# A change to a kernel

A Trainium2 kernel in raw Bass. Each change is traced through the code before it is run; then its result is given, and at the end why.

## The inputs

The reference program's inputs, by name, type and shape:

~~~text
x: float32 [128, 128, 128]
adj: float32 [128, 128]
L0_gnn_Wg0: float32 [128, 128]
L0_gnn_bg0: float32 [128]
L0_gnn_Wg1: float32 [128, 128]
L0_gnn_bg1: float32 [128]
L0_gnn_Wih: float32 [4, 512, 128]
L0_gnn_Whh: float32 [4, 512, 128]
L0_gnn_bih: float32 [4, 512]
L0_gnn_bhh: float32 [4, 512]
L1_gnn_W: float32 [128, 384]
L2_gnn_W1: float32 [256, 128]
L2_gnn_b1: float32 [256]
L2_gnn_g1: float32 [256]
L2_gnn_be1: float32 [256]
L2_gnn_W2: float32 [128, 256]
L2_gnn_b2: float32 [128]
L2_gnn_g2: float32 [128]
L2_gnn_be2: float32 [128]
L3_gnn_W: float32 [3, 128, 128]
L3_gnn_bias: float32 [128]
~~~

## The kernel

This version passes the check below. Parts that the changes do not touch are left out, as marked.

~~~python
from contextlib import ExitStack
import concourse.bass as bass
from concourse import mybir
ALU = mybir.AluOpType
ACT = mybir.ActivationFunctionType
AX = mybir.AxisListType
F32 = mybir.dt.float32
F32R = mybir.dt.float32r
BF16 = mybir.dt.bfloat16
P = 128
EPS = 1e-5
MASKED = -1e30
LANES = 3
LB = 8
LC = LB * P
HALF = LC // 2
GB = 4
GC = GB * P
HEADS = 4
DH = P // HEADS
SKIPS = 4
I, F, G, O = range(4)
# ... lines 23 to 161 left out
def wait_if(eng, sem, value):
    if not (isinstance(value, int) and value <= 0):
        eng.wait_ge(sem, value)
def gnn_stack(nc, x_sbd, adj, adjT, Wg0, bg0, Wg1, bg1, WihT, WhhT, bih, bhh, Wqkv, W1T, b1, g1, be1,
              W2T, b2, g2, be2, W3, bias3, out_tbd):
    B = x_sbd.shape[1]
    UNITS = B // LB
    GROUPS = B // GB
# ... lines 170 to 178 left out
    def cycles(order, do):
        for at, (what, n, unit) in enumerate(order):
            do(at, what, n, unit, unit % LANES, unit // LANES)
    def groups(eng, order, do, pairs=2):
        for head in range(2 * pairs):
            for what, part, late in order:
                if head >= late:
                    do(what, part, head - late, (head - late) % 2)
        with eng.Fori(pairs, GROUPS // 2) as i:
            for head in range(2):
                for what, part, late in order:
                    do(what, part, i * 2 + (head - late), (head - late) % 2)
        for head in range(GROUPS, GROUPS + max(late for _, _, late in order)):
            for what, part, late in order:
                if late > head - GROUPS:
                    do(what, part, head - late, (head - late) % 2)
    def late_groups(eng, order, do):
        def head_of(head, at):
            for what, part, late in order:
                if not isinstance(head, int) or 0 <= head - late < GROUPS:
                    do(what, part, head - late, (at - late) % 4)
        warm = 8
        for head in range(warm):
            head_of(head, head)
        with eng.Fori(warm // 4, GROUPS // 4) as i:
            for at in range(4):
                head_of(i * 4 + at, at)
        for head in range(GROUPS, GROUPS + max(late for _, _, late in order)):
            head_of(head, head)
    ctx = ExitStack()
    with ctx:
        def sb(name, cols, dt=F32):
            return ctx.enter_context(nc.sbuf_tensor(name, [P, cols], dt))
        def sem(name):
            return ctx.enter_context(nc.semaphore(name))
        def lane_sems(name):
            return [sem(f"{name}_{s}") for s in range(LANES)]
        banks = ctx.enter_context(nc.psum_tensor("banks", [P, 8, 512], F32))
        xs_all = sb("x_all", B * P)
        consts = sb("consts", 1024)
        mask = sb("mask", GC, BF16)
        ident_bf = sb("ident_bf", P, BF16)
        HOME = {("aggregate", 0): 4, ("attend", 0): 7, ("attend", 1): 7, ("attend", 2): 7, ("attend", 3): 7,
                ("back", 0): 7, ("first", 0): 5, ("first", 1): 4, ("keys", 0): 5, ("probT", 0): 4, ("probT", 1): 6,
                ("probT", 2): 7, ("probT", 3): 4, ("queries", 0): 6, ("turn", 0): 6, ("values", 0): 5}
        def home(what, part=0):
            return banks[:, HOME[(what, part)], :]
        class Area:
            def __init__(self, whole, at=0):
                self.whole, self.at = whole, at
            def take(self, cols):
                self.at += cols
                assert self.at <= self.whole.shape[1], (self.at, self.whole.shape)
                return self.whole[:, self.at - cols:self.at]
        def pair(pool, cols):
            return (pool.take(cols), pool.take(cols))
        def cut(hl, a, b):
# ... lines 236 to 242 stand in the diff
        bn_cols = c.take(16)
        bn_work = c.take(32)
        small = [c.take(6 * LB + 6 * LB) for _ in range(LANES)]
        maxes = c.take(GB * HEADS)
        shift_cols = c.take(2 * GB)
        hat_work = c.take(8)
        ones_sq = c.take(P)
        wqkv = sb("wqkv", 3 * P)[:, :]
        early = ExitStack()
        r = Area(early.enter_context(nc.sbuf_tensor("early_rounded", [P, LANES * 4 * LC + 2 * (7 * 4 + 3) * P + 4 * P],
                                                    F32R)))
        order = list(range(1, LANES)) + [0]
        mid_h = {lane: (pair(r, LC), pair(r, LC)) for lane in order}
        mid_r = [mid_h[lane][0] for lane in range(LANES)]
        h_r = [mid_h[lane][1] for lane in range(LANES)]
# ... lines 258 to 263 left out
        f = Area(early.enter_context(nc.sbuf_tensor("early_scratch", [P, LANES * 9 * HALF], F32)))
        x_in = [f.take(LC) for _ in range(LANES)]
        h_f = [f.take(LC) for _ in range(LANES)]
        gate_all = [f.take(4 * HALF) for _ in range(LANES)]
        gate_f = [[g[:, j * HALF:(j + 1) * HALF] for j in range(4)] for g in gate_all]
        cell_f = [f.take(HALF) for _ in range(LANES)]
        hs_f = [g[O] for g in gate_f]
        w = Area(xs_all)
# ... lines 272 to 279 left out
            ("gcn", 1, 0), ("gcn", 1, 1), ("gcn", 2, 0), ("gcn", 3, 0), ("gcn", 2, 1), ("gcn", 3, 1), ("gates",
            1, 0)))}
        def chunk(n):
            name, (hi, lo), k = CHUNKS[n]
            cols = slice(k * G4, (k + 1) * G4)
            return raw[name][:, cols], hi[:, cols], lo[:, cols]
# ... lines 286 to 296 stand in the diff
        agg_r = [pair(kept_r, GC) for _ in range(2)]
        mid = ExitStack()
        fm = Area(mid.enter_context(nc.sbuf_tensor("attention_scratch", [P, 18 * GC], F32)))
        xg, xT_f = fm.take(GC), fm.take(GC)
        q_f, k_f = fm.take(GC), fm.take(GC)
        prob = [fm.take(2 * HEADS * P) for _ in range(2)]
        probT = [fm.take(HEADS * P) for _ in range(GB)]
        vals = [fm.take(GB * HEADS * DH) for _ in range(2)]
        attT = fm.take(GC)
        rden, sums = fm.take(GB * HEADS), [fm.take(GB * HEADS) for _ in range(2)]
# ... lines 307 to 317 stand in the diff
        late_small = f3.take(2 * 12 * 2 * GB)
        x2_away = nc.dram_tensor("x2_away", [P, B, P], F32, kind="Internal").ap()
        weights_in, lstm_weights_in, lstm_weights_lo = sem("weights_in"), sem("lstm_weights_in"), sem("lstm_weights_lo")
        mask_in, lstm_weights_hi = sem("mask_in"), sem("lstm_weights_hi")
        late_weights_in = sem("late_weights_in")
        ident_zero, ident_one = sem("ident_zero"), sem("ident_one")
# ... lines 324 to 347 left out
        def each_batch(ap):
            return ap.unsqueeze(1).broadcast_to([P, LB // 2, P])
        def f32(ap):
            return ap.bitcast(F32)
        def by_batch(ap, n):
            return ap.rearrange("q (b t) -> q b t", b=n)
# ... lines 354 to 381 left out
        def ln_cols(s, nb):
            t = small[s]
            st = t[:, 0:6 * nb].rearrange("q (b k) -> q b k", k=6)
            rest = [t[:, 6 * LB + j * LB:6 * LB + j * LB + nb] for j in range(6)]
            return st, rest
        def ln_statistics(dve, y, s, nb, work, base, done, negate=False):
# ... lines 388 to 393 left out
            nc.vector.scalar_tensor_tensor(out=m2, in0=st[:, :, 2], scalar=P * EPS, in1=st[:, :, 5],
                                           op0=ALU.add, op1=ALU.add).then_inc(work, 1)
            dve.wait_ge(work, base + 2)
            nc.vector.scalar_tensor_tensor(out=q, in0=d, scalar=0.25, in1=d, op0=ALU.mult, op1=ALU.mult)
            nc.vector.scalar_tensor_tensor(out=mean, in0=d, scalar=-0.5 if negate else 0.5, in1=st[:, :, 4],
                                           op0=ALU.mult, op1=ALU.subtract if negate else ALU.add).then_inc(work, 1)
            dve.wait_ge(work, base + 3)
            nc.vector.scalar_tensor_tensor(out=var, in0=m2, scalar=1.0 / P, in1=q,
                                           op0=ALU.mult, op1=ALU.add).then_inc(done, 1)
        def ln_moments(pool, s, nb, work, base, done):
# ... lines 404 to 406 left out
            nc.gpsimd.tensor_tensor(m2, st[:, :, 2], st[:, :, 5], ALU.add).then_inc(work, 1)
            pool.wait_ge(work, base + 2)
            nc.gpsimd.tensor_tensor(half, d, minus_half[:, 0:nb], ALU.mult)
            nc.gpsimd.tensor_scalar(m2, m2, 1.0 / P, EPS, ALU.mult, ALU.add).then_inc(work, 1)
            pool.wait_ge(work, base + 3)
            nc.gpsimd.tensor_tensor(q, half, half, ALU.mult)
            nc.gpsimd.tensor_tensor(mean, half, st[:, :, 4], ALU.subtract).then_inc(work, 1)
            pool.wait_ge(work, base + 4)
            nc.gpsimd.tensor_tensor(var, m2, q, ALU.add).then_inc(done, 1)
# ... lines 416 to 423 left out
        def ln_apply(dst, y, s, nb):
            _, (_, _, _, mean, _, rstd) = ln_cols(s, nb)
            for b in range(nb):
                ins = nc.vector.tensor_scalar(dst[:, b * P:(b + 1) * P], y[:, b * P:(b + 1) * P],
                                              mean[:, b:b + 1], rstd[:, b:b + 1], ALU.subtract, ALU.mult)
# ... lines 429 to 448 left out
        agg_sums, agg_kept, agg_hi, agg_lo = (sem("agg_sums"),
                                                            sem("agg_kept"), sem("agg_hi"), sem("agg_lo"))
        w1_sums, bn1_done = sem("w1_sums"), sem("bn1_done")
        bn_work_done, bn_var, bn_rstd = sem("bn_work_done"), sem("bn_var"), sem("bn_rstd")
        aggb_hi, aggb_lo, w1b_sums, hid_kept = sem("aggb_hi"), sem("aggb_lo"), sem("w1b_sums"), sem("hid_kept")
# ... lines 454 to 461 stand in the diff
        def heads_of(ap):
            return ap.rearrange("q (h b j) -> q h b j", h=HEADS, b=GB // 2)
        def xcols(g, n=GC):
            if isinstance(g, int):
                return xs_all[:, g * n:(g + 1) * n]
# ... lines 467 to 471 left out
        def _(sp):
            def load(dst, src, sem=weights_in):
                sp.dma_start(dst, src).then_inc(sem, 16)
# ... lines 475 to 485 left out
            load(raw["bg0"], bg0.unsqueeze(0).broadcast_to([P, P]))
            load(raw["bg1"], bg1.unsqueeze(0).broadcast_to([P, P]))
            ORDER = order_of(SP_ORDER)
            def do(at_event, what, n, unit, lane, rr):
                if what == "load":
                    wait_if(sp, norm_work[lane], rr * 5 - 3)
                    sp.dma_start(by_batch(x_in[lane], LB), x_sbd[:, batches_of(unit), :])\
                      .then_inc(x_loaded[lane], 16)
                    weights_behind(unit)
            cycles(ORDER, do)
            for lane in range(1, LANES):
# ... lines 497 to 503 stand in the diff
                sp.dma_start(bn_cols[:, 6 + j:7 + j], v.unsqueeze(1)).then_inc(late_weights_in, 16)
            def rows(g):
                return slice(g * GB, g * GB + GB) if isinstance(g, int) else bass.ds(g * GB, GB)
            def put_away(g):
                sp.wait_ge(x2_kept, g + 1)
                sp.dma_start(x2_away[:, rows(g), :], by_batch(x2_f, GB)).then_inc(x2_stored, 16)
            put_away(0)
            with sp.Fori(1, GROUPS) as g:
                put_away(g)
            def fetch(g, u):
                if isinstance(g, int) and g == 0:
                    sp.wait_ge(x2_stored, 16 * GROUPS)
                    sp.wait_ge(bn1_done, 2 * GROUPS)
                wait_if(sp, y3_made, g - 1)
                sp.dma_start(by_batch(x2_back[u], GB), x2_away[:, rows(g), :]).then_inc(x2_loaded[u], 16)
            def put(g, u):
                sp.wait_ge(out_ready, g + 1)
                sp.dma_start(out_tbd[:, rows(g), :], by_batch(o_f[u], GB)).then_inc(out_stored[u], 16)
            for g in range(6):
                fetch(g, g % 2)
            with sp.Fori(0, GROUPS // 2 - 3) as i:
# ... lines 525 to 527 left out
            for g in range(GROUPS - 6, GROUPS):
                put(g, g % 2)
            for u in range(2):
                sp.wait_ge(out_stored[u], 16 * (GROUPS // 2))
        LATE = 5 + 1 + 6
        @block.gpsimd
        def _(pool):
            nc.gpsimd.memset(ident, 0.0).then_inc(ident_zero, 1)
# ... lines 536 to 540 left out
            nc.gpsimd.affine_select(out=ident, in_=ident, compare_op=ALU.not_equal, fill=1.0, base=0,
# ... lines 542 to 547 left out
            def do(at_event, what, n, unit, lane, rr):
# ... lines 549 to 555 left out
            cycles(ORDER[:-1], do)
            do_unit = do
            def last_unit():
                cycles(ORDER[-1:], do_unit)
            def mix_masks():
                pool.wait_ge(late_weights_in, 16 * LATE)
# ... lines 562 to 564 left out
            def do(what, part, g, place):
                if what == "copy":
                    if isinstance(g, int) and g == 0:
                        pool.wait_ge(x1_kept[0], 1)
                        for lane in range(LANES):
                            pool.wait_ge(gate_sums[lane], units_of(lane) * NGATE)
                    if isinstance(g, int) and g == 2:
                        for lane in range(LANES):
# ... lines 573 to 575 left out
                    if isinstance(g, int) and g == 0:
                        last_unit()
                        mix_masks()
                    if isinstance(g, int) and g == 2:
                        prepare()
                    if isinstance(g, int) and g == 3:
                        split_late_weights()
                if what == "padd":
                    pool.wait_ge(y_made, g + 1)
                    nc.gpsimd.tensor_tensor(y_f, y_f, xcols(g), ALU.add).then_inc(y_sums, 1)
                if what == "rstd":
# ... lines 587 to 591 left out
                    nc.gpsimd.tensor_tensor(shift_cols[:, 0:GB], mean, rstd, ALU.mult).then_inc(shift2, 1)
            def prepare():
                pool.wait_ge(hat_work_done, 4)
                nc.gpsimd.tensor_tensor(hat_work[:, 5:6], hat_work[:, 4:5], minus_half[:, 0:1], ALU.pow)\
                  .then_inc(hat_pow, 1)
            def split_late_weights():
                for n, (name, (hi, lo)) in enumerate(splits2):
                    pool.wait_ge(late_hi, n + 1)
                    nc.gpsimd.tensor_tensor(lo, raw2[name], f32(hi), ALU.subtract).then_inc(late_lo, 1)
            groups(pool, [("copy", 0, 0), ("rstd", 0, 4), ("padd", 0, 3)], do, pairs=4)
# ... lines 602 to 607 left out
            def do(what, part, g, place):
                pool.wait_ge(late_var, g + 1)
                wait_if(pool, out_ready, g - 5)
                wait_if(pool, x3_kept, min(g - 1, GROUPS) if isinstance(g, int) else g - 1)
                _, _, _, mean, var, rstd = late_cols(place % 2)
                lo = GB if isinstance(g, int) and g >= GROUPS else 0
                hi = GB if isinstance(g, int) and g < 4 else 2 * GB
                nc.gpsimd.tensor_tensor(rstd[:, lo:hi], var[:, lo:hi], minus_half[:, lo:hi], ALU.pow)\
                  .then_inc(late_rstd, 1)
                pool.wait_ge(late_rstd, g + 1)
                if hi == GB:
                    nc.gpsimd.memset(shift_cols[:, (place % 2) * GB:(place % 2) * GB + GB], 0.0).then_inc(shift4, 1)
# ... lines 620 to 630 stand in the diff
        def _(act):
            def copy(dst, src):
                return nc.scalar.activation(dst, src, ACT.Copy)
            act.wait_ge(weights_in, 16 * NCONV)
            for name, (hi, _) in splits:
                copy(hi, raw[name]).then_inc(weights_hi, 1)
            act.wait_ge(rows_zero, 1)
            for row in (0, 32, 64):
                copy(bias0_rows[row:row + 1, :], raw["bg0"][row:row + 1, :]).then_inc(rows_hi, 1)
            copy(bias1_rows, raw["bg1"]).then_inc(rows_hi, 1)
            act.wait_ge(rowsum_product, 1)
            copy(rowsum_rows, bank(0, 3)[:, 0:P]).then_inc(rows_hi, 1)
            def weights_high(n):
                act.wait_ge(lstm_weights_in, 16 * NLSTM)
                whole, hi, _ = chunk(n)
                copy(hi, whole).then_inc(lstm_weights_hi, 1)
            ORDER = order_of(ACT_ORDER)
            def do(at_event, what, n, unit, lane, rr):
                if what == "split":
                    act.wait_ge(x_loaded[lane], rr * 16 + 16)
                    copy(x_r[lane][0], x_in[lane]).then_inc(x_hi[lane], 1)
                if what == "gcn":
                    for half in range(2):
# ... lines 654 to 656 left out
                        sums = bank(bank_set(what, n, unit), (0, 2, 0, 2)[n] + half)
                        if n == 0 or n == 2:
                            copy(mid_r[lane][0][:, cols], sums).then_inc(gcn_hi[lane], 1)
                        elif n == 1:
                            nc.scalar.activation(h_r[lane][0][:, cols], sums, ACT.Relu).then_inc(gcn_hi[lane], 1)
                        else:
                            nc.scalar.activation(time_major(h_r[lane][0][:, cols]), turned(sums), ACT.Relu)\
                              .then_inc(gcn_hi[lane], 1)
                if what == "gates":
# ... lines 666 to 671 left out
                    for j, gate in enumerate(step[4]):
                        act.wait_ge(gate_sums[lane], rr * NGATE + gate_at[n] + j + 1)
                        at = (step[0] - 1) * 4 + gate
                        nc.scalar.activation(gate_f[lane][gate][:, 0:cols],
                                             bank(bank_set("lstm", n, unit), gate)[:, 0:cols],
                                             ACT.Tanh if gate == G else ACT.Sigmoid,
                                             bias=lstm_bias[:, at:at + 1]).then_inc(gates_open[lane], 1)
# ... lines 679 to 683 left out
            def with_weights(at_event, what, n, unit, lane, rr):
                do(at_event, what, n, unit, lane, rr)
# ... lines 686 to 688 left out
            def do(what, part, g, place):
                if what == "turned":
# ... lines 691 to 694 left out
                    copy(xT_f, home("turn")).then_inc(xT_kept, 1)
                    if isinstance(g, int) and g == 3:
                        act.wait_ge(late_weights_in, 16 * LATE)
                        for name, (hi, _) in splits2:
                            copy(hi, raw2[name]).then_inc(late_hi, 1)
                if what == "keys":
                    act.wait_ge(k_sums, g + 1)
                    wait_if(act, scores, g)
                    copy(k_f, home("keys")).then_inc(k_kept, 1)
# ... lines 704 to 707 left out
                if what == "values":
                    act.wait_ge(v_sums, g + 1)
                    wait_if(act, attended, (g - 1) * GB)
                    copy(vals[place], home("values")).then_inc(v_kept, 1)
# ... lines 712 to 714 left out
                if what == "probT":
                    act.wait_ge(prob_turned, g * GB + part + 1)
                    wait_if(act, attended, (g - 1) * GB + part + 1)
                    copy(probT[part], home("probT", part)).then_inc(probT_kept, 1)
                if what == "att":
                    act.wait_ge(attended, g * GB + GB)
                    wait_if(act, att_turned, g)
                    copy(attT, home("attend", 0)).then_inc(att_kept, 1)
                if what == "norm":
# ... lines 724 to 727 left out
                    for b in range(GB):
                        ins = nc.scalar.activation(x2_f[:, b * P:(b + 1) * P], y_f[:, b * P:(b + 1) * P], ACT.Identity,
                                                   bias=shift_cols[:, b:b + 1], scale=rstd[:, b:b + 1])
                    ins.then_inc(x2_kept, 1)
                if what == "aggregated":
                    act.wait_ge(agg_sums, g + 1)
                    wait_if(act, w1_sums, (g - 1) * 2)
                    copy(agg_r[place][0], home("aggregate")).then_inc(agg_hi, 1)
                    copy(xcols(g), home("aggregate")).then_inc(agg_kept, 1)
            groups(act, [("probT", 3, 3), ("norm", 0, 4), ("queries", 0, 1), ("att", 0, 3), ("exp", 0, 2),
            ("turned", 0, 0), ("values", 0, 1), ("probT", 0, 2), ("probT", 1, 2), ("exp", 1, 2),
            ("aggregated", 0, 4), ("probT", 2, 2), ("keys", 0, 0)], do, pairs=4)
            act.wait_ge(bn_work_done, 6)
            def hidden(i, u):
                g = i * 2 + u
                for m in range(2):
                    act.wait_ge(w1b_sums, g * 2 + m + 1)
                    wait_if(act, w2_sums, g - 1)
                    nc.scalar.activation(hid_f[u][m], banks[:, 2 * u + m, :], ACT.Relu, bias=bn_work[:, 14 + m:15 + m],
                                         scale=bn_work[:, 10 + m:11 + m]).then_inc(hid_kept, 1)
            def second_sums(i, u):
                g = i * 2 + u
                act.wait_ge(w2_sums, g + 1)
                copy(xcols(g), banks[:, 4 + u, :]).then_inc(z_kept, 1)
# ... lines 752 to 758 left out
            with act.Fori(1, GROUPS // 2 - 1) as i:
                hidden_pair(i)
            hidden(GROUPS // 2 - 1, 1)
            second_sums(GROUPS // 2 - 1, 0)
            second_sums(GROUPS // 2 - 1, 1)
            act.wait_ge(bn_work_done, 11)
            def do(what, part, g, place):
                if what == "scaled":
# ... lines 767 to 781 stand in the diff
                    _, _, _, _, _, rstd = late_cols(place % 2)
                    for b in range(GB):
                        at = (place % 2) * GB + b
                        ins = nc.scalar.activation(o_f[place % 2][:, b * P:(b + 1) * P],
# ... lines 786 to 793 stand in the diff
                dve.wait_ge(rows_zero, 2)
                for row in (0, 32):
                    nc.vector.memset(f32(ones_rows[row:row + 1, :]), 1.0).then_inc(rows_made, 1)
                dve.wait_ge(rows_hi, 5)
                for row, rows, whole in ((64, bias0_rows, raw["bg0"]), (32, bias1_rows, raw["bg1"]),
                                         (32, rowsum_rows, bank(0, 3)[:, 0:P])):
                    nc.vector.tensor_tensor(rows[row:row + 1, :], whole[row:row + 1, :], f32(rows[row:row + 1, :]),
                                            ALU.subtract).then_inc(rows_made, 1)
            def gate_bias():
                dve.wait_ge(lstm_weights_in, 16 * NLSTM)
                nc.vector.tensor_tensor(lstm_bias, bias_parts[:, 0:4 * SKIPS], bias_parts[:, 4 * SKIPS:8 * SKIPS],
                                        ALU.add).then_inc(consts_made, 1)
            def mask_parts():
                dve.wait_ge(mask_in, 16 * 2)
                dve.wait_ge(ident_one, 1)
                nc.vector.tensor_copy(ident_bf[:, :], ident)
                for b in range(GB):
                    nc.vector.tensor_scalar(mask[:, b * P:(b + 1) * P], raw["adj"], 0.0, MASKED,
                                            ALU.is_equal, ALU.mult)
            def weights_low(n):
                dve.wait_ge(lstm_weights_hi, n + 1)
                whole, hi, lo = chunk(n)
                nc.vector.tensor_tensor(lo, whole, f32(hi), ALU.subtract).then_inc(lstm_weights_lo, 1)
            bias_rows()
            ORDER = order_of(DVE_ORDER)
            def do(at_event, what, n, unit, lane, rr):
# ... lines 820 to 823 left out
                if what == "gcn":
                    for half in range(2):
# ... lines 826 to 828 left out
                        sums = bank(bank_set(what, n, unit), (0, 2, 0, 2)[n] + half)
                        if n == 0 or n == 2:
                            nc.vector.tensor_tensor(mid_r[lane][1][:, cols], sums, f32(mid_r[lane][0][:, cols]),
                                                    ALU.subtract).then_inc(gcn_lo[lane], 1)
                        elif n == 1:
                            nc.vector.scalar_tensor_tensor(out=h_r[lane][1][:, cols], in0=sums, scalar=0.0,
                                                           in1=f32(h_r[lane][0][:, cols]), op0=ALU.max,
                                                           op1=ALU.subtract).then_inc(gcn_lo[lane], 1)
                        else:
                            nc.vector.scalar_tensor_tensor(out=time_major(h_r[lane][1][:, cols]),
                                                           in0=turned(sums), scalar=0.0,
                                                           in1=f32(time_major(h_r[lane][0][:, cols])), op0=ALU.max,
                                                           op1=ALU.subtract).then_inc(gcn_lo[lane], 1)
                if what == "cell":
# ... lines 843 to 849 left out
                    if t == 0:
                        nc.vector.tensor_tensor(cell, gi, gg, ALU.mult).then_inc(cells[lane], 1)
                    else:
                        later = rr * NLATER + sum(q[1] > 0 for q in STEPS[:n])
                        nc.vector.tensor_tensor(gi, gi, gg, ALU.mult)
                        dve.wait_ge(gates_open[lane], at + 3)
                        nc.vector.tensor_tensor(cell, gf, cell, ALU.mult).then_inc(cell_parts[lane], 1)
                        dve.wait_ge(cell_parts[lane], later + 1)
                        nc.vector.tensor_tensor(cell, cell, gi, ALU.add).then_inc(cells[lane], 1)
                if what == "hidden":
# ... lines 860 to 866 left out
                    nc.vector.tensor_tensor(view(src), like_windows(gate_f[lane][O], step),
                                            like_windows(gate_f[lane][G], step), ALU.mult).then_inc(states[lane], 1)
# ... lines 869 to 873 left out
                if what == "residual":
                    for half in range(2):
                        cols = slice(half * HALF, (half + 1) * HALF)
                        dve.wait_ge(h_turned[lane], rr * 2 + half + 1)
                        nc.vector.tensor_tensor(h_f[lane][:, cols], x_in[lane][:, cols],
                                                bank(bank_set(what, n, unit), half), ALU.add)\
# ... lines 880 to 883 left out
                if what == "norm":
                    dve.wait_ge(rstds[lane], rr + 1)
                    ln_apply(xcols(unit, LC), h_f[lane], lane, LB).then_inc(x1_kept[lane], 1)
            def with_weights(at_event, what, n, unit, lane, rr):
                do(at_event, what, n, unit, lane, rr)
# ... lines 889 to 895 left out
            cycles(ORDER, with_weights)
            def hat_sums():
                dve.wait_ge(late_weights_in, 16 * LATE)
                dve.wait_ge(adjk_made, 3)
                nc.vector.tensor_tensor(nadj, nadj, ident, ALU.add)
                nc.vector.tensor_tensor(nadjT, nadjT, ident, ALU.add).then_inc(hat_work_done, 1)
# ... lines 902 to 907 stand in the diff
                nc.vector.tensor_tensor(hat_work[:, 3:4], hat_work[:, 0:1], hat_work[:, 1:2], ALU.add)\
                  .then_inc(hat_work_done, 1)
                dve.wait_ge(hat_work_done, 3)
                nc.vector.tensor_tensor(hat_work[:, 4:5], hat_work[:, 3:4], hat_work[:, 2:3], ALU.subtract)\
                  .then_inc(hat_work_done, 1)
            def hat_scaled():
                dve.wait_ge(hat_pow, 1)
                nc.vector.tensor_scalar(diag, ident, hat_work[:, 5:6], None, ALU.mult).then_inc(hat_work_done, 1)
                nc.vector.tensor_scalar(nadjT, nadjT, hat_work[:, 5:6], None, ALU.mult).then_inc(hat_work_done, 1)
            def hat_made():
                dve.wait_ge(hat_work_done, 6)
                dve.wait_ge(hat_product, 1)
                nc.vector.tensor_tensor(raw2["hatT"], nadjT, home("attend")[:, 0:P], ALU.mult).then_inc(hat_turned, 1)
            def do(what, part, g, place):
                if what == "soft":
                    if isinstance(g, int) and g == 1 and part == 0:
# ... lines 924 to 926 left out
                    score = banks[:, 0:HEADS, part * 2 * P:(part + 1) * 2 * P].rearrange("q h (b j) -> q h b j", b=GB // 2)
                    n = GB // 2 * HEADS
                    largest = maxes[:, part * n:(part + 1) * n].rearrange("q (h b) -> q h b", h=HEADS)
                    nc.vector.tensor_reduce(out=largest, in_=score, axis=AX.X, op=ALU.max).then_inc(row_max, 1)
                    dve.wait_ge(row_max, g * 2 + part + 1)
                    wait_if(dve, prob_turned, (g - 1) * GB + 2 * part + 2)
                    nc.vector.tensor_tensor(heads_of(prob[part]), score,
                                            largest.unsqueeze(3).broadcast_to([P, HEADS, GB // 2, P]),
                                            ALU.subtract).then_inc(shifted, 1)
                    if isinstance(g, int) and g == 0 and part == 1:
                        hat_sums()
                if what == "sum":
# ... lines 939 to 941 left out
                    nc.vector.tensor_reduce(out=sums[place][:, part * n:(part + 1) * n].rearrange("q (b h) -> q h b", h=HEADS),
                                            in_=heads_of(prob[part]), axis=AX.X, op=ALU.add).then_inc(summed, 1)
                if what == "add":
                    dve.wait_ge(summed, g * 2 + 2)
                    nc.vector.reciprocal(rden, sums[place]).then_inc(inverted, 1)
# ... lines 947 to 949 left out
                    parts = [ap.rearrange("q (n d) -> q n d", d=DH) for ap in (y_f, home("back"))]
                    nc.vector.tensor_tensor(parts[0], parts[1], rden.unsqueeze(2).broadcast_to([P, GB * HEADS, DH]),
                                            ALU.mult).then_inc(y_made, 1)
                if what == "stats":
                    if isinstance(g, int) and g == 0:
                        for lane in range(LANES):
# ... lines 956 to 958 left out
                if what == "agg_low":
                    dve.wait_ge(agg_kept, g + 1)
                    nc.vector.tensor_tensor(agg_r[place][1], home("aggregate"), f32(agg_r[place][0]), ALU.subtract)\
# ... lines 962 to 970 left out
            dve.wait_ge(bn1_done, 2 * GROUPS)
# ... lines 972 to 976 left out
            nc.vector.tensor_tensor(bn_work[:, 4:6], mv[:, :, 0], bn_cols[:, 0:2], ALU.add).then_inc(bn_work_done, 1)
            nc.vector.tensor_scalar(bn_work[:, 6:8], mv[:, :, 1], EPS, None, ALU.add).then_inc(bn_var, 1)
# ... lines 979 to 1011 left out
            last_pair = GROUPS // 2 - 1
# ... lines 1013 to 1016 left out
            dve.wait_ge(bn2_done, GROUPS)
            nc.vector.bn_aggr(bn_work[:, 0:2], bn2_stats).then_inc(bn_work_done, 1)
            dve.wait_ge(bn_work_done, 7)
            nc.vector.tensor_tensor(bn_work[:, 4:5], bn_work[:, 0:1], bn_cols[:, 6:7], ALU.add)\
              .then_inc(bn_work_done, 1)
            nc.vector.tensor_scalar(bn_work[:, 6:7], bn_work[:, 1:2], EPS, None, ALU.add).then_inc(bn_var, 1)
# ... lines 1023 to 1026 left out
            dve.wait_ge(hid_kept, 2 * GROUPS)
            nc.vector.tensor_tensor(bn_work[:, 10:11], bn_work[:, 8:9], bn_cols[:, 7:8], ALU.mult)\
              .then_inc(bn_work_done, 1)
            dve.wait_ge(bn_work_done, 10)
            nc.vector.scalar_tensor_tensor(out=bn_work[:, 14:15], in0=bn_work[:, 12:13], scalar=bn_work[:, 10:11],
                                           in1=bn_cols[:, 8:9], op0=ALU.mult, op1=ALU.add).then_inc(bn_work_done, 1)
            def statistics(k, third, fourth, place):
                st, d, m2, mean, var, _ = late_cols(place % 2)
# ... lines 1035 to 1039 left out
                nc.vector.scalar_tensor_tensor(out=m2, in0=st[:, :, 2], scalar=P * EPS, in1=st[:, :, 5],
                                               op0=ALU.add, op1=ALU.add).then_inc(late_work, 1)
                dve.wait_ge(late_work, k * 3 + 2)
                nc.vector.scalar_tensor_tensor(out=var, in0=d, scalar=0.25, in1=d, op0=ALU.mult, op1=ALU.mult)
                if third:
                    nc.vector.scalar_tensor_tensor(out=mean[:, 0:GB], in0=d[:, 0:GB], scalar=0.5, in1=st[:, 0:GB, 4],
                                                   op0=ALU.mult, op1=ALU.add)
                if fourth:
                    nc.vector.scalar_tensor_tensor(out=mean[:, -GB:], in0=d[:, -GB:], scalar=-0.5,
                                                   in1=st[:, -GB:, 4], op0=ALU.mult, op1=ALU.subtract)
                nc.vector.tensor_scalar(m2, m2, 1.0 / P, None, ALU.mult).then_inc(late_work, 1)
                dve.wait_ge(late_work, k * 3 + 3)
                nc.vector.tensor_tensor(var, m2, var, ALU.add).then_inc(late_var, 1)
            def add_third(g, place):
                st = late_cols(place % 2)[0]
                dve.wait_ge(z_turned, g + 1)
                wait_if(dve, late_rstd, g - 1)
                wait_if(dve, x3_kept, g - 1)
                dve.wait_ge(x2_loaded[place % 2], (g - place % 2) * 8 + 16)
                nc.vector.tensor_tensor(y3[place % 2], banks[:, 0, :], x2_back[place % 2], ALU.add)\
                  .then_inc(y3_made, 1)
                dve.wait_ge(y3_made, g + 1)
                for b in range(GB):
                    ins = nc.vector.bn_stats(st[:, b, :], y3[place % 2][:, b * P:(b + 1) * P])
# ... lines 1064 to 1072 stand in the diff
                return ins
# ... lines 1074 to 1096 stand in the diff
            with dve.Fori(2, GROUPS // 4) as i:
                for at in range(4):
                    late_round(i * 4 + at, at)
            for k in range(GROUPS, GROUPS + 4):
                late_round(k, k % 4)
        @block.tensor
        def _(pe):
            def banks_free(event):
# ... lines 1105 to 1107 left out
                lane, rr = unit % LANES, unit // LANES
# ... lines 1109 to 1120 left out
            def do(at_event, what, n, unit, lane, rr):
                banks_of = bank_set(what, n, unit)
                if what == "gcn":
                    for half in range(2):
# ... lines 1125 to 1132 left out
                        if n == 1:
                            pe.wait_ge(rows_zero, 2)
                            pe.wait_ge(rows_made, 5)
                            pe.matmul(by_batch(out, LB // 2), bias0_rows, each_batch(rowsum_rows), start=True, stop=False)
                            ins = mm3(pe, out, wg0_r, cut(mid_r[lane], half * HALF, (half + 1) * HALF), start=False)
                        else:
                            if n == 2:
                                pe.matmul(by_batch(out, LB // 2), ones_rows, each_batch(bias1_rows), start=True, stop=False)
# ... lines 1141 to 1206 left out
            def do(what, part, g, place):
# ... lines 1208 to 1247 left out
                if what == "attend":
# ... lines 1249 to 1254 left out
                    for h in range(HEADS):
                        rows, of = slice(h * DH, (h + 1) * DH), (part * HEADS + h) * DH
                        ins = pe.matmul(banks[rows, HOME[(what, part)], part * P:(part + 1) * P],
                                        vals[place][:, of:of + DH], probT[part][:, h * P:(h + 1) * P],
                                        start=True, stop=True)
                    ins.then_inc(attended, 1)
                if what == "back":
                    pe.wait_ge(att_kept, g + 1)
                    for b in range(GB):
                        ins = pe.transpose(home(what)[:, b * P:(b + 1) * P], attT[:, b * P:(b + 1) * P], ident)
                    ins.then_inc(att_turned, 1)
                if what == "aggregate":
                    pe.wait_ge(x2_kept, g + 1)
                    for b in range(GB):
                        ins = pe.matmul(home(what)[:, b * P:(b + 1) * P], x2_f[:, b * P:(b + 1) * P], raw2["hatT"],
                                        start=True, stop=True)
                    ins.then_inc(agg_sums, 1)
                if what == "first":
                    if isinstance(g, int) and g == 0:
                        pe.wait_ge(late_lo, len(splits2))
                    pe.wait_ge(agg_lo, g + 1)
                    mm3(pe, home(what, part), cut(w1_r, part * P, (part + 1) * P), agg_r[place]).then_inc(w1_sums, 1)
            groups(pe, ATTENTION, do, pairs=4)
            pe.wait_ge(bn1_done, 2 * GROUPS)
            def first_again(i, u):
                g = i * 2 + u
                pe.wait_ge(aggb_lo, g + 1)
                for m in range(2):
                    wait_if(pe, hid_kept, (g - 2) * 2 + m + 1)
                    mm3(pe, banks[:, 2 * u + m, :], cut(w1_r, m * P, (m + 1) * P), agg_r[u]).then_inc(w1b_sums, 1)
            def second_layer(i, u):
                g = i * 2 + u
                wait_if(pe, z_kept, g - 1)
                for m in range(2):
                    pe.wait_ge(hid_kept, g * 2 + m + 1)
                    ins = pe.matmul(banks[:, 4 + u, :], raw2["w2"][:, m * P:(m + 1) * P], hid_f[u][m], start=m == 0,
                                    stop=m == 1)
                ins.then_inc(w2_sums, 1)
            last_pair = GROUPS // 2 - 1
# ... lines 1294 to 1306 left out
            pe.wait_ge(bn2_done, GROUPS)
            pe.wait_ge(z_kept, GROUPS)
            def do(what, part, g, place):
                if what == "turn":
                    pe.wait_ge(z_scaled, g + 1)
                    wait_if(pe, y3_made, g)
# ... lines 1313 to 1339 stand in the diff
           L1_gnn_W, L2_gnn_W1, L2_gnn_b1, L2_gnn_g1, L2_gnn_be1, L2_gnn_W2, L2_gnn_b2, L2_gnn_g2, L2_gnn_be2,
           L3_gnn_W, L3_gnn_bias):
    import numpy as np
    import concourse.bacc as bacc
    from concourse.bass_utils import run_bass_kernel_spmd
    def gate_columns(a):
        return np.asarray(a).reshape(SKIPS * 4, P).T
    def halves(a):
        return np.asarray(a).reshape(2, P).T
    laid = {
# ... lines 1350 to 1356 left out
        'W1T': np.asarray(L2_gnn_W1).T, 'b1': halves(L2_gnn_b1), 'g1': halves(L2_gnn_g1), 'be1': halves(L2_gnn_be1),
        'W2T': np.asarray(L2_gnn_W2).T.reshape(2, P, P).transpose(1, 0, 2).reshape(P, -1),
        'b2': L2_gnn_b2, 'g2': L2_gnn_g2, 'be2': L2_gnn_be2,
        'W3': np.asarray(L3_gnn_W).transpose(1, 0, 2).reshape(P, -1), 'bias3': L3_gnn_bias,
# ... lines 1361 to 1363 left out
    for name in _INS:
        a = np.ascontiguousarray(laid[name])
        arrays[f"in_{name}_dram"] = a
        args.append(nc.dram_tensor(f"in_{name}_dram", a.shape, mybir.dt.from_np(a.dtype), kind="ExternalInput").ap())
    shape = laid['x'].shape
    args.append(nc.dram_tensor("out_dram", shape, F32, kind="ExternalOutput").ap())
# ... lines 1370 to 1372 left out
~~~

## The check

Each version is built for the chip and then run in the instruction-level simulator with its race detector on. The run must end, and the outputs must be finite and agree with the reference within bounds. A version can fail by a data race, a semaphore race, a deadlock, NaN or inf, wrong values, a read of memory that it has not written, or a refusal by the build. The simulator fills memory that was never written with NaN and refuses most reads of bytes that still belong to an earlier tile.

## Change 1, to the kernel above

~~~diff
--- before.py
+++ after.py
@@ -236,7 +236,6 @@
             return (hl[0][:, a:b], hl[1][:, a:b])
         c = Area(consts)
         ident = c.take(P)
-        out_bias = c.take(1)
         lstm_bias = c.take(SKIPS * 4)
         bias_parts = c.take(2 * SKIPS * 4)
         minus_half = c.take(2 * LB)
@@ -286,11 +285,12 @@
         early.close()
         kept_r = Area(sb("kept_rounded", 4 * GC + 2 * 2 * P, F32R))
         w1_r = pair(kept_r, 2 * P)
-        assert kept_r.whole.shape[1] + 14 * P <= (LANES - 1) * 4 * LC
-        kept = Area(sb("kept_scratch", 14 * P + GROUPS * 18))
+        assert kept_r.whole.shape[1] + 15 * P <= (LANES - 1) * 4 * LC
+        kept = Area(sb("kept_scratch", 15 * P + GROUPS * 18))
         raw2 = {"w1": kept.take(2 * P), "w2": kept.take(2 * P), "w3": kept.take(3 * P), "hatT": kept.take(P),
                 "adjk": kept.take(3 * P)}
         nadj, nadjT, diag = kept.take(P), kept.take(P), kept.take(P)
+        bias_rows3 = kept.take(P)
         splits2 = [("w1", w1_r)]
         bn1_stats = kept.take(GROUPS * 2 * 6)
         bn2_stats = kept.take(GROUPS * 6)
@@ -307,11 +307,12 @@
         y_f, x2_f = fm.take(GC), fm.take(GC)
         mid.close()
         f3 = Area(sb("late_scratch", 21 * GC))
-        mix_f = [f3.take(GB * 3 * P) for _ in range(2)]
-        z_f, oT_f = f3.take(GC), f3.take(GC)
+        proj_f = [f3.take(GB * 2 * P) for _ in range(2)]
+        z_f, x3T_f = f3.take(GC), f3.take(GC)
         y3 = [f3.take(GC) for _ in range(2)]
         y4 = [f3.take(GC) for _ in range(2)]
-        x3_f = [f3.take(GC) for _ in range(4)]
+        x3_f = [f3.take(GC) for _ in range(2)]
+        rest_f = [f3.take(GC) for _ in range(4)]
         o_f = [f3.take(GC) for _ in range(2)]
         x2_back = [f3.take(GC) for _ in range(2)]
         hid_f = [[y3[u], y4[u]] for u in range(2)]
@@ -454,8 +455,9 @@
         w2_sums, z_kept, bn2_done = sem("w2_sums"), sem("z_kept"), sem("bn2_done")
         z_scaled, z_turned, y3_made, y4_made = sem("z_scaled"), sem("z_turned"), sem("y3_made"), sem("y4_made")
         late_work, late_var, late_rstd, shift4 = sem("late_work"), sem("late_var"), sem("late_rstd"), sem("shift4")
-        x3_kept, mixed, mixes_kept = sem("x3_kept"), sem("mixed"), sem("mixes_kept")
-        w3_sums, w3_kept, o_turned = sem("w3_sums"), sem("w3_kept"), sem("o_turned")
+        x3_kept, projected, proj_kept = sem("x3_kept"), sem("projected"), sem("proj_kept")
+        x3_turned, x3T_kept, mix_sums = sem("x3_turned"), sem("x3T_kept"), sem("mix_sums")
+        biased, own_added, own_scale_made = sem("biased"), sem("own_added"), sem("own_scale_made")
         x2_stored, x2_loaded = sem("x2_stored"), [sem(f"x2_loaded_{u}") for u in range(2)]
         out_ready, out_stored = sem("out_ready"), [sem(f"out_stored_{u}") for u in range(2)]
         NCONV, NLSTM = 5, 4
@@ -497,7 +499,7 @@
                 sp.wait_ge(gate_sums[lane], units_of(lane) * NGATE)
             for dst, src in ((raw2["w1"], W1T), (raw2["w2"], W2T), (raw2["w3"], W3), (nadj, adj), (nadjT, adjT)):
                 sp.dma_start(dst, src).then_inc(late_weights_in, 16)
-            sp.dma_start(out_bias, bias3.unsqueeze(1)).then_inc(late_weights_in, 16)
+            sp.dma_start(bias_rows3, bias3.unsqueeze(0).broadcast_to([P, P])).then_inc(late_weights_in, 16)
             for j, v in enumerate((b1, g1, be1)):
                 sp.dma_start(bn_cols[:, 2 * j:2 * j + 2], v).then_inc(late_weights_in, 16)
             for j, v in enumerate((b2, g2, be2)):
@@ -620,11 +622,20 @@
                 else:
                     nc.gpsimd.tensor_tensor(shift_cols[:, (place % 2) * GB:(place % 2) * GB + GB],
                                             mean[:, GB:2 * GB], rstd[:, GB:2 * GB], ALU.mult).then_inc(shift4, 1)
+            def add_bias(g, place):
+                pool.wait_ge(x3_kept, g + 1)
+                wait_if(pool, y4_made, g - 3)
+                nc.gpsimd.tensor_tensor(by_batch(rest_f[place], GB), by_batch(x3_f[place % 2], GB),
+                                        bias_rows3.unsqueeze(1).broadcast_to([P, GB, P]), ALU.add).then_inc(biased, 1)
             for head in range(8):
+                if head:
+                    add_bias(head - 1, (head - 1) % 4)
                 do("rstds", 0, head, head % 4)
             with pool.Fori(2, GROUPS // 4) as i:
                 for at in range(4):
+                    add_bias(i * 4 + (at - 1), (at - 1) % 4)
                     do("rstds", 0, i * 4 + at, at)
+            add_bias(GROUPS - 1, (GROUPS - 1) % 4)
             for head in range(GROUPS, GROUPS + 4):
                 do("rstds", 0, head, head % 4)
         @block.scalar
@@ -767,15 +778,14 @@
                     wait_if(act, z_turned, g)
                     nc.scalar.activation(z_f, xcols(g), ACT.Identity, bias=bn_work[:, 14:15],
                                          scale=bn_work[:, 10:11]).then_inc(z_scaled, 1)
-                if what == "mixed":
-                    act.wait_ge(mixed, g * GB + part + 1)
-                    wait_if(act, w3_sums, g - 1)
-                    at = part * 3 * P
-                    copy(mix_f[place % 2][:, at:at + 3 * P], banks[:, 2 + part, 0:3 * P]).then_inc(mixes_kept, 1)
-                if what == "sums":
-                    act.wait_ge(w3_sums, g + 1)
-                    wait_if(act, o_turned, g)
-                    nc.scalar.activation(oT_f, banks[:, 1, :], ACT.Identity, bias=out_bias).then_inc(w3_kept, 1)
+                if what == "crossed":
+                    act.wait_ge(x3_turned, g + 1)
+                    wait_if(act, projected, g * 3)
+                    copy(x3T_f, banks[:, 1, :]).then_inc(x3T_kept, 1)
+                if what == "projected":
+                    act.wait_ge(projected, g * 3 + part + 1)
+                    wait_if(act, mix_sums, g - 1)
+                    copy(proj_f[place % 2][:, part * GC:(part + 1) * GC], banks[:, 4 + part, :]).then_inc(proj_kept, 1)
                 if what == "norm":
                     act.wait_ge(shift4, g + 5)
                     wait_if(act, out_stored[place % 2], (g - place % 2) * 8)
@@ -786,8 +796,8 @@
                                                    y4[place % 2][:, b * P:(b + 1) * P], ACT.Identity,
                                                    bias=shift_cols[:, at:at + 1], scale=rstd[:, GB + b:GB + b + 1])
                     ins.then_inc(out_ready, 1)
-            late_groups(act, [("norm", 0, 6), ("sums", 0, 4), ("scaled", 0, 0), ("mixed", 0, 3), ("mixed", 1, 3), ("mixed", 2, 3),
-                              ("mixed", 3, 3)], do)
+            late_groups(act, [("norm", 0, 6), ("scaled", 0, 0), ("projected", 0, 3), ("projected", 1, 3),
+                              ("crossed", 0, 2)], do)
         @block.vector
         def _(dve):
             def bias_rows():
@@ -902,6 +912,8 @@
                 dve.wait_ge(hat_work_done, 1)
                 nc.vector.tensor_reduce(out=hat_work[:, 0:1], in_=nadj, axis=AX.X, op=ALU.add)
                 nc.vector.tensor_reduce(out=hat_work[:, 1:2], in_=nadjT, axis=AX.X, op=ALU.add)
+                nc.vector.tensor_reduce(out=hat_work[:, 6:7], in_=raw2["adjk"][:, 0:P], axis=AX.X, op=ALU.add)\
+                  .then_inc(own_scale_made, 1)
                 nc.vector.tensor_tensor(diag, nadj, ident, ALU.mult).then_inc(hat_work_done, 1)
                 dve.wait_ge(hat_work_done, 2)
                 nc.vector.tensor_reduce(out=hat_work[:, 2:3], in_=diag, axis=AX.X, op=ALU.add)
@@ -1064,9 +1076,10 @@
                 return ins
             def add_fourth(g, place):
                 st = late_cols(place % 2)[0]
-                dve.wait_ge(o_turned, g + 1)
+                dve.wait_ge(mix_sums, g + 1)
+                dve.wait_ge(own_added, g + 1)
                 wait_if(dve, out_ready, g - 1)
-                nc.vector.tensor_tensor(y4[place % 2], banks[:, 6, :], x3_f[place], ALU.add).then_inc(y4_made, 1)
+                nc.vector.tensor_tensor(y4[place % 2], banks[:, 2, :], rest_f[place], ALU.add).then_inc(y4_made, 1)
                 dve.wait_ge(y4_made, g + 1)
                 for b in range(GB):
                     ins = nc.vector.bn_stats(st[:, GB + b, :], y4[place % 2][:, b * P:(b + 1) * P])
@@ -1074,23 +1087,31 @@
             def norm_third(g, place):
                 _, _, _, mean, _, rstd = late_cols(place % 2)
                 dve.wait_ge(late_rstd, g + 1)
-                wait_if(dve, y4_made, g - 3)
-                wait_if(dve, mixed, (g - 3) * GB)
+                wait_if(dve, x3_turned, g - 1)
+                wait_if(dve, biased, g - 1)
                 for b in range(GB):
-                    ins = nc.vector.tensor_scalar(x3_f[place][:, b * P:(b + 1) * P],
+                    ins = nc.vector.tensor_scalar(x3_f[place % 2][:, b * P:(b + 1) * P],
                                                   y3[place % 2][:, b * P:(b + 1) * P], mean[:, b:b + 1],
                                                   rstd[:, b:b + 1], ALU.subtract, ALU.mult)
                 ins.then_inc(x3_kept, 1)
+            def add_own(g, place):
+                dve.wait_ge(projected, g * 3 + 3)
+                dve.wait_ge(biased, g + 1)
+                nc.vector.scalar_tensor_tensor(out=rest_f[place], in0=banks[:, 3, :], scalar=hat_work[:, 6:7],
+                                               in1=rest_f[place], op0=ALU.mult, op1=ALU.add).then_inc(own_added, 1)
+            dve.wait_ge(own_scale_made, 1)
             def late_round(k, at):
                 third = not isinstance(k, int) or k < GROUPS
                 fourth = not isinstance(k, int) or k >= 4
                 if fourth:
                     ins = add_fourth(k - 4, at)
+                if not isinstance(k, int) or 1 <= k <= GROUPS:
+                    norm_third(k - 1, (at - 1) % 4)
+                if not isinstance(k, int) or 3 <= k < GROUPS + 3:
+                    add_own(k - 3, (at - 3) % 4)
                 if third:
                     ins = add_third(k, at)
                 ins.then_inc(late_work, 1)
-                if not isinstance(k, int) or 1 <= k <= GROUPS:
-                    norm_third(k - 1, (at - 1) % 4)
                 statistics(k, third, fourth, at)
             for k in range(8):
                 late_round(k, k % 4)
@@ -1313,27 +1334,35 @@
                     for b in range(GB):
                         ins = pe.transpose(banks[:, 0, b * P:(b + 1) * P], z_f[:, b * P:(b + 1) * P], ident)
                     ins.then_inc(z_turned, 1)
-                if what == "mix":
+                if what == "cross":
                     pe.wait_ge(x3_kept, g + 1)
-                    wait_if(pe, mixes_kept, (g - 1) * GB + part + 1)
-                    pe.matmul(banks[:, 2 + part, 0:3 * P], x3_f[place][:, part * P:(part + 1) * P], raw2["adjk"],
-                              start=True, stop=True).then_inc(mixed, 1)
+                    wait_if(pe, x3T_kept, g)
+                    for b in range(GB):
+                        ins = pe.transpose(banks[:, 1, b * P:(b + 1) * P], x3_f[place % 2][:, b * P:(b + 1) * P], ident)
+                    ins.then_inc(x3_turned, 1)
+                if what == "project":
+                    pe.wait_ge(x3T_kept, g + 1)
+                    wait_if(pe, proj_kept, (g - 1) * 2 + part + 1)
+                    for b in range(2):
+                        at = (part * 2 + b) * P
+                        ins = pe.matmul(banks[:, 4 + part, b * 2 * P:(b + 1) * 2 * P], x3T_f[:, at:at + P],
+                                        raw2["w3"][:, P:3 * P], start=True, stop=True)
+                    ins.then_inc(projected, 1)
+                if what == "own":
+                    wait_if(pe, own_added, g)
+                    for b in range(GB):
+                        ins = pe.matmul(banks[:, 3, b * P:(b + 1) * P], x3T_f[:, b * P:(b + 1) * P],
+                                        raw2["w3"][:, 0:P], start=True, stop=True)
+                    ins.then_inc(projected, 1)
                 if what == "sums":
-                    pe.wait_ge(mixes_kept, g * GB + GB)
-                    wait_if(pe, w3_kept, g)
-                    mixes = mix_f[place % 2].rearrange("q (b k t) -> q b k t", b=GB, k=3)
-                    for k in range(3):
-                        ins = pe.matmul(by_batch(banks[:, 1, :], GB), raw2["w3"][:, k * P:(k + 1) * P],
-                                        mixes[:, :, k, :], start=k == 0, stop=k == 2)
-                    ins.then_inc(w3_sums, 1)
-                if what == "back":
-                    pe.wait_ge(w3_kept, g + 1)
+                    pe.wait_ge(proj_kept, g * 2 + 2)
                     wait_if(pe, y4_made, g)
-                    for b in range(GB):
-                        ins = pe.transpose(banks[:, 6, b * P:(b + 1) * P], oT_f[:, b * P:(b + 1) * P], ident)
-                    ins.then_inc(o_turned, 1)
-            late_groups(pe, [("sums", 0, 4), ("mix", 0, 3), ("mix", 1, 3), ("mix", 2, 3), ("mix", 3, 3), ("back", 0, 4),
-                             ("turn", 0, 0)], do)
+                    halves = proj_f[place % 2].rearrange("q (b k o) -> q b k o", b=GB, k=2)
+                    for k in range(1, 3):
+                        ins = pe.matmul(by_batch(banks[:, 2, :], GB), raw2["adjk"][:, k * P:(k + 1) * P],
+                                        halves[:, :, k - 1, :], start=k == 1, stop=k == 2)
+                    ins.then_inc(mix_sums, 1)
+            late_groups(pe, [("project", 0, 3), ("project", 1, 3), ("own", 0, 3), ("cross", 0, 2), ("turn", 0, 0), ("sums", 0, 3)], do)
 _INS = ['x', 'adj', 'adjT', 'Wg0', 'bg0', 'Wg1', 'bg1', 'WihT', 'WhhT', 'bih', 'bhh', 'Wqkv', 'W1T', 'b1', 'g1', 'be1',
         'W2T', 'b2', 'g2', 'be2', 'W3', 'bias3']
 def kernel(x, adj, L0_gnn_Wg0, L0_gnn_bg0, L0_gnn_Wg1, L0_gnn_bg1, L0_gnn_Wih, L0_gnn_Whh, L0_gnn_bih, L0_gnn_bhh,
~~~

### Trace

1. Hunks in order.
- `out_bias` column leaves `consts`.
- `kept_scratch` grows to 15·P for `bias_rows3`.
- `late_scratch` is re-cut: `proj_f` 2×1024, `x3T_f`, `x3_f` two slots, `rest_f` four.
- Semaphores: five removed, eight added.
- The bias DMA becomes a broadcast.
- GpSimd gains `add_bias`.
- ScalarE: "mixed"/"sums" give way to "crossed" (bank 1) and "projected" (banks 4, 5).
- VectorE: a row sum into `hat_work[:, 6:7]`, `add_fourth` on bank 2, `norm_third` moved earlier, new `add_own` (bank 3).
- TensorE: "cross", "project", "own", "sums".

2. Space. `kept`: 2+2+3+1+3 = 11 blocks, plus three, plus `bias_rows3` = 15 blocks; 12+6 = 18 columns per group. Exactly full. The assert: `kept_r` 2560 + 1920 = 4480 ≤ 8192. `late_scratch`: 2048+1024+1024+1024+1024+2048+1024+1024 = 10240, the old sum too, plus 192 for `late_small`, against 10752.

3. Does the 128-column shift or the re-cut put a buffer over live bytes? `bias_rows3` lies in columns 4352..4479 of the early region, inside the part of lanes 1 and 2; its load follows `sp.wait_ge(gate_sums[lane], ...)` on those lanes. `hid_f` (y3, y4) moves from relative 4096 to 3072, from `probT` to `prob[1]` and half of `probT`. The first write follows `act.wait_ge(bn_work_done, 6)`, which VectorE reaches only after `bn1_done` for all groups, so after all attention work. `o_f` and `x2_back` still begin at 8192 and 9216. The attention buffers slide 512 bytes over early storage; some waits for them are left out, but the printed `copy` waits on `gate_sums` of all lanes first.

4. Algebra. Old: `mix` gives x3ᵀ·A_k, then W_kᵀ times that, [o, node], turned back. New: `project` is `x3T`ᵀ·W = x3·W_k as [node, o]; `sums` uses `raw2["adjk"]` slice k as stationary, giving A_kᵀ·(x3·W_k). Same product, already turned. `w3` slices P:3P are k = 1, 2, and `halves[:, :, k - 1, :]` takes them as b, k, o, the order in which `banks[:, 4 + part, b * 2 * P:...]` was filled.

5. The k = 0 term becomes a per-row scalar: `tensor_reduce(out=hat_work[:, 6:7], in_=raw2["adjk"][:, 0:P]`. That equals A_0ᵀ only when A_0 is diagonal. `mix_masks` (lines 562 to 564) is left out, so this is not settled by printed lines; the name "own" agrees with a diagonal but proves nothing. The read follows `dve.wait_ge(adjk_made, 3)`. `hat_work` has 8 columns, and 0 to 5 are the printed others. Its increment goes to a new semaphore, so the `hat_work_done` counts 2, 3, 4 and 6 hold; `dve.wait_ge(own_scale_made, 1)` orders the later scalar read.

6. Bias: `pool.wait_ge(late_weights_in, 16 * LATE)` in `mix_masks` covers the load, still one of twelve. o is now the free axis, so a row broadcast is right. `add_bias` has SBUF operands only, legal on GpSimd. `add_own` takes in0 from PSUM, in1 from SBUF: one PSUM tensor input, which the Trainium skill permits on VectorE.

7. `projected` count: three per group, order project 0, project 1, own. ScalarE waits `g * 3 + part + 1`: g=0 gives 1, 2; g=5 gives 16, 17. `add_own` waits 3g+3. "crossed" waits 3g before overwriting `x3T_f`, which covers own(g-1), its last reader. "own" has no wait on `x3T_kept`; does it need one? It follows project of the same g on TensorE, which waited `g + 1`.

8. PSUM reuse. Bank 1: cross waits `x3T_kept` g. Bank 2: sums waits `y4_made` g. Bank 3: own waits `own_added` g. Banks 4, 5: project waits `(g - 1) * 2 + part + 1`; for g=1, part=1 that is 2, the second copy of group 0. The phase's entry waits `bn2_done` and `z_kept` for all groups free the older users. `start=True` twice in a bank clears bits, not data, and those products do not accumulate; bank 2's pair uses start at k=1 only and holds no other open group.

9. Slot reuse. `x3_f` has two slots: `norm_third` of g overwrites g-2 and waits `x3_turned` g-1 and `biased` g-1, both readers. `rest_f` has four: `add_bias` of g overwrites g-4 and waits `y4_made` g-3, its last reader. `proj_f` of g overwrites g-2 and waits `mix_sums` g-1. `add_fourth` waits `own_added` g+1 before reading the in-place sum.

10. Moving `norm_third` before `add_third`: does it starve? Round k needs `late_rstd` k, from rstds(k-1). GpSimd first runs add_bias(k-2), needing `x3_kept` k-1, given by round k-1 before its statistics, and `y4_made` k-5, from round k-2. Head 1: add_bias(0) needs norm_third(0) in round 1, which needs only rstds(0), already issued. No cycle.

11. Round 8 in full. add_fourth(4): `mix_sums` 5 from TensorE head 7, whose sums(4) needs `y4_made` 4 from round 7, and `proj_kept` 10 from ScalarE head 7. norm_third(7): `x3_turned` 6 from cross(5), head 7; `biased` 6. add_own(5): `projected` 18 from own(5), head 8, which needs `own_added` 5, round 7, and `x3T_kept` 6, ScalarE head 7. add_third(8): turn(8) follows cross(6), which needs `x3_kept` 7 from round 7. Every need points backwards.

12. Tail. TensorE now ends at head GROUPS+2, where sums(GROUPS-1) falls. add_own runs k = 3..GROUPS+2, g = 0..GROUPS-1. The last add_bias needs `x3_kept` GROUPS, from round GROUPS. For k ≥ GROUPS, `ins` is the last bn_stats of add_fourth, incremented after other code was emitted; norm_third and add_own return nothing into `ins`, so `late_work` still gets one increment that covers the fourth's statistics.

13. Small columns: statistics(k) overwrites the mean of round k-2. norm_third(k-2) ran on VectorE in round k-1, and statistics(k) first waits for `late_work` 3k+1, given by a later bn_stats of VectorE; GpSimd's read for the shift is covered by add_fourth's `out_ready` k-5, behind ScalarE's norm(k-6) and `shift4` k-1. At k=6 that is `out_ready` 1 and `shift4` 5. In rounds 0 to 3 GpSimd memsets the shift.

14. Weighing. No fault follows from the printed lines. The riskiest new access is the in-place update of `rest_f` across GpSimd and VectorE, closed by `wait_if(pool, y4_made, g - 3)` and `dve.wait_ge(biased, g + 1)`. The open doubt is whether slice 0 of `adjk` is diagonal; otherwise wrong values. The forecast is a pass.

Verdict before the run: it passes the check (chance of passing: 82 in 100).

### Result

The version passed the check. It also gave the right result on a Trainium2 chip.

## Why change 1 passed

A near version failed with a data race:

~~~text
PsumBankConflict: PSUM bank conflict (core 0): DVE READ(banks) and the earlier Activation READ(banks) both use PSUM bank 2, partitions 0-31, and nothing orders them: the earlier instruction is Activation instruction #1606 and engine DVE is only synchronized with Activation instructions through #1604.
Prior Instruction I-3678 : ACT Activation wait:S[projected]>=1 out=[dt.float32@late_scratch_set:[[10752, 128], [1, 256]]] in=[dt.float32@banks_set+1152:[[4096, 128], [1, 256]], 0, 1, 0] func=ActivationFunctionType.Copy  update:S[proj_kept]++1
[cut]
~~~

From that version to this one (the hunks that bear on the fault; 2 others are left out):

~~~diff
--- before.py
+++ after.py
@@ -781,11 +781,10 @@
                 if what == "crossed":
                     act.wait_ge(x3_turned, g + 1)
-                    wait_if(act, projected, g * GB)
+                    wait_if(act, projected, g * 3)
                     copy(x3T_f, banks[:, 1, :]).then_inc(x3T_kept, 1)
                 if what == "projected":
-                    act.wait_ge(projected, g * GB + part + 1)
+                    act.wait_ge(projected, g * 3 + part + 1)
                     wait_if(act, mix_sums, g - 1)
-                    at = part * 2 * P
-                    copy(proj_f[place % 2][:, at:at + 2 * P], banks[:, 2 + part, P:3 * P]).then_inc(proj_kept, 1)
+                    copy(proj_f[place % 2][:, part * GC:(part + 1) * GC], banks[:, 4 + part, :]).then_inc(proj_kept, 1)
                 if what == "norm":
                     act.wait_ge(shift4, g + 5)
@@ -1097,9 +1096,8 @@
                 ins.then_inc(x3_kept, 1)
             def add_own(g, place):
-                dve.wait_ge(projected, g * GB + GB)
+                dve.wait_ge(projected, g * 3 + 3)
                 dve.wait_ge(biased, g + 1)
-                rest = by_batch(rest_f[place], GB)
-                nc.vector.scalar_tensor_tensor(out=rest, in0=banks[:, 2:2 + GB, 0:P], scalar=hat_work[:, 6:7], in1=rest,
-                                               op0=ALU.mult, op1=ALU.add).then_inc(own_added, 1)
+                nc.vector.scalar_tensor_tensor(out=rest_f[place], in0=banks[:, 3, :], scalar=hat_work[:, 6:7],
+                                               in1=rest_f[place], op0=ALU.mult, op1=ALU.add).then_inc(own_added, 1)
             dve.wait_ge(own_scale_made, 1)
             def late_round(k, at):
@@ -1345,18 +1343,25 @@
                 if what == "project":
                     pe.wait_ge(x3T_kept, g + 1)
-                    wait_if(pe, proj_kept, (g - 1) * GB + part + 1)
+                    wait_if(pe, proj_kept, (g - 1) * 2 + part + 1)
+                    for b in range(2):
+                        at = (part * 2 + b) * P
+                        ins = pe.matmul(banks[:, 4 + part, b * 2 * P:(b + 1) * 2 * P], x3T_f[:, at:at + P],
+                                        raw2["w3"][:, P:3 * P], start=True, stop=True)
+                    ins.then_inc(projected, 1)
+                if what == "own":
                     wait_if(pe, own_added, g)
-                    pe.matmul(banks[:, 2 + part, 0:3 * P], x3T_f[:, part * P:(part + 1) * P], raw2["w3"],
-                              start=True, stop=True).then_inc(projected, 1)
+                    for b in range(GB):
+                        ins = pe.matmul(banks[:, 3, b * P:(b + 1) * P], x3T_f[:, b * P:(b + 1) * P],
+                                        raw2["w3"][:, 0:P], start=True, stop=True)
+                    ins.then_inc(projected, 1)
                 if what == "sums":
-                    pe.wait_ge(proj_kept, g * GB + GB)
+                    pe.wait_ge(proj_kept, g * 2 + 2)
                     wait_if(pe, y4_made, g)
                     halves = proj_f[place % 2].rearrange("q (b k o) -> q b k o", b=GB, k=2)
                     for k in range(1, 3):
-                        ins = pe.matmul(by_batch(banks[:, 6, :], GB), raw2["adjk"][:, k * P:(k + 1) * P],
+                        ins = pe.matmul(by_batch(banks[:, 2, :], GB), raw2["adjk"][:, k * P:(k + 1) * P],
                                         halves[:, :, k - 1, :], start=k == 1, stop=k == 2)
                     ins.then_inc(mix_sums, 1)
-            late_groups(pe, [("project", 0, 3), ("project", 1, 3), ("project", 2, 3), ("project", 3, 3),
-                             ("cross", 0, 2), ("turn", 0, 0), ("sums", 0, 3)], do)
+            late_groups(pe, [("project", 0, 3), ("project", 1, 3), ("own", 0, 3), ("cross", 0, 2), ("turn", 0, 0), ("sums", 0, 3)], do)
 _INS = ['x', 'adj', 'adjT', 'Wg0', 'bg0', 'Wg1', 'bg1', 'WihT', 'WhhT', 'bih', 'bhh', 'Wqkv', 'W1T', 'b1', 'g1', 'be1',
         'W2T', 'b2', 'g2', 'be2', 'W3', 'bias3']
~~~

The easiest break is ScalarE and VectorE reading TensorE's products while nothing orders them. `add_own` waits for `projected` and `biased`, not for `proj_kept`, so it may run beside ScalarE's copies. The message reports two unordered reads of one bank and quadrant, and the Trainium skill's PSUM page gives the rule: two engines may not use one bank and quadrant at once, reads against reads and disjoint columns included.

In this last phase the code holds by separating banks. "own" writes `banks[:, 3, ...]`, read only by `add_own`, while ScalarE copies `banks[:, 4 + part, :]`. Bank 2 is read by `add_fourth` alone, and bank 1 by "crossed".

In the near version each `banks[:, 2 + part, 0:3 * P]` held all three products of a batch. ScalarE took columns `P:3 * P` and VectorE took `banks[:, 2:2 + GB, 0:P]`, both released by `projected`. The message's offset 1152 is 2·512 + 128, its width 256 is 2·P, and its `projected>=1` is group 0, part 0: the `proj_kept` copy. The printed part of the message does not show the VectorE instruction, but it names a read of bank 2, and in this phase of the near version only `add_own` makes one on VectorE: `add_third` reads bank 0, and the sums that `add_fourth` reads lay in bank 6. It reports VectorE synchronized only through #1604, short of #1606.

TensorE's rewrites are closed by `wait_if(pe, own_added, g)` for bank 3 and `(g - 1) * 2 + part + 1` on `proj_kept` for banks 4 and 5.

The trace in hindsight. No conclusion is found false, but step 11 is not "in full" as it says: among other waits it leaves out the `out_ready` 3 of add_fourth(4), which ScalarE's norm(2) gives at head 8 and which points backwards too. Step 8 came nearest the deciding place: its waits do protect each bank against TensorE's next write. It did not ask whether ScalarE and VectorE read one bank at the same time, which is what the near version got wrong. The bank numbers in steps 1 and 8 answer that, but the trace never drew the conclusion, and step 14 named `rest_f` as riskiest instead.

The recounts hold: 10240 plus 192 in 10752, three `projected` increments per group, and the needs that step 11 lists. Step 5 left open whether slice 0 of `adjk` is diagonal, as `mix_masks` is not printed; the agreeing values settle the row sum for the inputs run. Step 3 also leaned on early-storage waits partly left out; the run reported no race there.

To carry over. When a change lets ScalarE and VectorE consume parts of one TensorE result without a wait between them, check that their reads fall in different PSUM banks or quadrants; disjoint columns are not enough.
